# A change to a kernel

A Trainium2 kernel in raw Bass. Each change is traced through the code before it is run; then its result is given, and at the end why.

## The inputs

From the reference program:

~~~python
kernel_name = 'mk_gnn_ffn_d1_gnn_r8_351ed9'
~~~

The reference program's inputs, by name, type and shape:

~~~text
x: float32 [6250, 256]
src: int32 [206250]
dst: int32 [206250]
L0_gnn_W: float32 [4, 256, 64]
L0_gnn_a_src: float32 [4, 64]
L0_gnn_a_dst: float32 [4, 64]
L0_ffn_gate_w: float32 [256, 16]
L0_ffn_gate_b: float32 [16]
L0_ffn_w1: float32 [16, 256, 512]
L0_ffn_b1: float32 [16, 512]
L0_ffn_w2: float32 [16, 512, 256]
L0_ffn_b2: float32 [16, 256]
L0_ffn_gamma: float32 [256]
L0_ffn_beta: float32 [256]
~~~

## The kernel

This version passes the check below. Parts that the changes do not touch are left out, as marked.

~~~python
from contextlib import ExitStack
import concourse.bass as bass
from concourse import mybir
F32 = mybir.dt.float32
I32 = mybir.dt.int32
BF16 = mybir.dt.bfloat16
ALU = mybir.AluOpType
ACT = mybir.ActivationFunctionType
AX = mybir.AxisListType
P = 128
G = 4
RING = 8
# ... lines 13 to 20 left out
BATCH = 3
TINY = 1e-30
RMAX = bass.bass_isa.ReduceOp.max
# ... lines 24 to 29 stand in the diff
    counted = rounds is None
    if counted:
        rounds = (count - head - tail) // unroll
    def peeled(i):
        for stage, lag in stages:
            if 0 <= i - lag and (not counted or i - lag < count):
                stage(i - lag, (i - lag) % unroll, (i - lag) // unroll)
    for i in range(head):
        peeled(i)
    with eng.Fori(0, rounds) as r:
        for u in range(unroll):
            for stage, lag in stages:
                at = head + u - lag
                stage(r * unroll + at, at % unroll, r + at // unroll)
    if counted:
        for i in range(head + rounds * unroll, count + last):
            peeled(i)
        return
    for i in range(last):
        for stage, lag in stages:
# ... lines 50 to 55 stand in the diff
    N, D = out.shape
    HEADS, DH = a_src.shape
    EXPERTS, _, F = w1.shape
    TOP = 2
    NT = -(-N // P)
    REST = N - (NT - 1) * P
    KD = D // P
    FC = F // P
    ROW = D + HEADS
# ... lines 65 to 70 stand in the diff
    FULL_CHUNKS = E // P
    KEPT = NT - 1 - 32
    DR, HEAD = 4, 12
    MOST = (N * TOP + EXPERTS * (P - 1)) // P
    TILES = HEAD + -(-(MOST - HEAD) // DR) * DR
    assert N * TOP // P > HEAD
# ... lines 77 to 81 left out
    def sem(name):
        return nc.alloc_semaphore(name=name)
# ... lines 84 to 89 left out
    with whole:
# ... lines 91 to 102 left out
        iota_f = sb(attention, "iota_f", [P, 512])
# ... lines 104 to 112 left out
        visit_base = sb(graph, "visit_base", [P, VISITS])
        visit_tile = sb(graph, "visit_tile", [1, VISITS], I32)
        visit_group = sb(graph, "visit_group", [1, VISITS], I32)
        visit_word = sb(graph, "visit_word", [1, VISITS], I32)
# ... lines 117 to 119 left out
        BULK = 6
        def bulk_rstd(step, stats, at, ready):
# ... lines 122 to 127 left out
            nc.vector.scalar_tensor_tensor(out=a, in0=b, scalar=1.0 / D, in1=a, op0=ALU.mult, op1=ALU.add).then_inc(ready, 1)
        def stepper(eng, semaphore, base=0):
            count = [0]
            def step(instruction):
                count[0] += 1
                instruction.then_inc(semaphore, 1)
                eng.wait_ge(semaphore, base + count[0])
            return step
        apart = sem("apart")
# ... lines 137 to 139 left out
        PART = (NT - 1) // XC
# ... lines 141 to 155 left out
        with ExitStack() as ctx:
# ... lines 157 to 183 left out
            def _(sp):
# ... lines 185 to 227 left out
            def _(act):
# ... lines 229 to 236 left out
                def root(part, at):
                    act.wait_ge(a_var, part + 1)
                    nc.scalar.activation(rstd[:, at], ln_tmp[:, 0, at], ACT.Sqrt, bias=eps_col[:, 0:1]).then_inc(a_root, 1)
# ... lines 240 to 256 left out
            def _(pool):
# ... lines 258 to 260 left out
                nc.gpsimd.iota(iota_i[:, :], [[1, 512]], base=0, channel_multiplier=0).then_inc(a_const, 1)
                nc.gpsimd.iota(iota_pi[:, :], [[1, 1]], base=0, channel_multiplier=1).then_inc(a_const, 1)
                pool.wait_ge(a_identz, 1)
                nc.gpsimd.affine_select(out=ident[:, :], in_=ident[:, :], compare_op=ALU.not_equal, fill=1.0,
                                        base=0, pattern=[[-1, P]], channel_multiplier=1).then_inc(a_const, 1)
                def arrive(part):
                    pool.wait_ge(a_x[part], 16)
                    pool.sem_inc(a_arrived, 1)
                def arrive_turned(pieces):
                    for i in pieces:
                        pool.wait_ge(a_xT[i], 16)
                        pool.sem_inc(a_turned, 1)
# ... lines 273 to 289 left out
            def _(dve):
# ... lines 291 to 296 left out
                for k in range(2):
                    nc.vector.tensor_tensor(wprod[:, k, :, :], wcat[:, :, 0:D], over(rows_bc[:, k * D:(k + 1) * D].unsqueeze(1), [P, KD, D]),
                                            ALU.mult).then_inc(a_wprod, 1)
# ... lines 300 to 303 left out
                def centre(c):
                    dve.wait_ge(a_sums, 1)
                    nc.vector.scalar_tensor_tensor(out=centred[:, c, :], in0=psW[:, 0:D + 2 * HEADS], scalar=-1.0 / D, in1=wcat[:, c, :],
                                                   op0=ALU.mult, op1=ALU.add).then_inc(a_centred, 1)
# ... lines 308 to 325 left out
                def next_part(t, s, r):
# ... lines 327 to 347 left out
                def find_spread(i, lo, hi):
# ... lines 349 to 351 left out
                    nc.vector.tensor_scalar(spread[:, i, HEADS:SH], spread[:, i, SH:SH + HEADS], -1.0, None, ALU.mult).then_inc(a_spread, 1)
                def aside(t, s, r):
# ... lines 354 to 362 left out
                    if t == TABLES + 3:
# ... lines 364 to 367 left out
                        nc.vector.tensor_scalar(below[:, 0, 0:VISITS], iota_f[:, 0:VISITS], thr[:, 2:3], None, ALU.is_ge).then_inc(a_ge, 1)
                        nc.vector.tensor_scalar(below[:, 1, 0:GROUPS], iota_f[:, 0:GROUPS], thr[:, 1:2], None, ALU.is_gt).then_inc(a_ge, 1)
                    if t == TABLES + 6:
                        dve.wait_ge(a_cnt, 2)
                        step(nc.vector.tensor_scalar(visit_base[:, :], psA[1][:, 0:VISITS], -float(P), None, ALU.mult))
                        step(nc.vector.tensor_copy(visit_tile[:, :], psA[1][0:1, 0:VISITS]))
                        step(nc.vector.scalar_tensor_tensor(out=visit_group[:, :], in0=psA[1][0:1, 0:VISITS], scalar=-1.0,
                                                            in1=iota_f[0:1, 0:VISITS], op0=ALU.mult, op1=ALU.add))
                        step(nc.vector.tensor_scalar(visit_slot[:, :], visit_group[:, :], RING - 1, None, ALU.bitwise_and))
# ... lines 377 to 382 stand in the diff
                    if t == EARLY + 5:
                        dve.wait_ge(a_edges[0], 16)
                        step(nc.vector.tensor_scalar(dst_mod[:, :], dst_raw[:, :], P - 1, None, ALU.bitwise_and))
                        nc.vector.tensor_copy(dst_mod_h[:, :], dst_mod[:, :]).then_inc(a_mod, 1)
                pipeline(dve, NT, PART, PART, [(next_part, 0), (aside, 0), (copy_es, 3)], tail=PART + 1)
# ... lines 388 to 394 left out
                nc.vector.tensor_scalar(npass_i[:, :], npass_f[:, 1:2], float(PASSES_MAX), None, ALU.min).then_inc(a_passes, 1)
# ... lines 396 to 399 left out
            def _(pe):
# ... lines 401 to 405 left out
                def aside(t, s, r):
# ... lines 407 to 411 left out
                    if t == TABLES + 4:
                        pe.wait_ge(a_ge, 2)
                        nc.tensor.matmul(psA[1][:, 0:VISITS], ones[0:NT, :], below[0:NT, 0, 0:VISITS], start=True, stop=True).then_inc(a_cnt, 1)
                        nc.tensor.matmul(psA[2][:, 0:GROUPS], ones[0:NT, :], below[0:NT, 1, 0:GROUPS], start=True, stop=True).then_inc(a_cnt, 1)
# ... lines 416 to 430 left out
        nc.all_engine_barrier()
        b_vstep = sem("b_vstep")
        b_pstep = sem("b_pstep"); b_nodes = sem("b_nodes")
# ... lines 434 to 440 stand in the diff
        b_fstep = sem("b_fstep"); b_rden = sem("b_rden"); b_scaled = sem("b_scaled"); b_added = sem("b_added")
        b_stats = sem("b_stats"); b_var = sem("b_var")
        SETTLED = 3 * PART
# ... lines 444 to 449 stand in the diff
            decided = sb(ctx, "decided", [P, NT, HEADS])
            pass_tmp = sb(ctx, "pass_tmp", [P, NT, HEADS])
            passes_left = sb(ctx, "passes_left", [P, 32])
            rden_b = pass_tmp
            stats_b = decided[:, :, :].rearrange("p t h -> p (t h)")[:, 0:PART * 6].rearrange("p (t c) -> p t c", c=6)
            ring = sb(ctx, "ring", [P, RING, G, ROW])
            es_edge = sb(ctx, "es_edge", [P, 4, G, HEADS])
            S = xs[:, KEPT:KEPT + 2 * SR, :].rearrange("p (s o) c -> p s (o c)", o=2).rearrange("p s (g e) -> p s g e", g=G)
            ST = xs[:, KEPT + 2 * SR:KEPT + 4 * SR, :].rearrange("p (s o) c -> p s (o c)", o=2)
            dst_bc = sb(ctx, "dst_bc", [P, RING, G * P], BF16)
            earg = sb(ctx, "earg", [P, 4, 3, G * HEADS])
            msg = sb(ctx, "msg", [P, SR, G, ROW])
            psE = [ps(ctx, f"psEb{i}") for i in range(SR // 2)]
            psM = [ps(ctx, f"psMb{i}") for i in range(2)]
            psP = [ps(ctx, f"psPb{i}") for i in range(2)]
            def dest_of(s):
                return psE[s // 2][:, (s % 2) * G * SH:(s % 2 + 1) * G * SH]
            block = ctx.enter_context(nc.Block())
            @block.sync
            def _(sp):
                npass = sp.value_load(npass_i[0:1, 0:1], min_val=1, max_val=PASSES_MAX)
                with sp.Fori(0, npass) as k:
# ... lines 472 to 516 stand in the diff
                            nc.gpsimd.indirect_dma_start(ring[:, s, c, :], None, z_table,
# ... lines 518 to 538 stand in the diff
                                                      over(level[:, :].unsqueeze(1), [P, NT, HEADS]), ALU.add))
                    pass_step(nc.vector.scalar_tensor_tensor(out=pass_tmp[:, :, :], in0=pass_tmp[:, :, :], scalar=SLOPE,
                                                             in1=pass_tmp[:, :, :], op0=ALU.mult, op1=ALU.max))
                    pass_step(nc.vector.scalar_tensor_tensor(out=nodes[:, :, HEADS:SH], in0=decided[:, :, :], scalar=FAR,
                                                             in1=pass_tmp[:, :, :], op0=ALU.mult, op1=ALU.add))
# ... lines 544 to 546 left out
                    pass_step(nc.vector.tensor_scalar(passes_left[:, 2:3], passes_left[:, 1:2], -1.0, 1.0, ALU.mult, ALU.add))
                    for h in range(HEADS):
                        nc.vector.tensor_tensor(acc[:, :, h * DH:(h + 1) * DH], acc[:, :, h * DH:(h + 1) * DH],
# ... lines 550 to 601 stand in the diff
                            nc.vector.tensor_scalar(at, at, passes_left[:, 1:2], passes_left[:, 2:3], ALU.mult, ALU.add).then_inc(b_rden, 1)
# ... lines 603 to 669 stand in the diff
                    def weight(v, s, r):
                        n = v - CLOSED - 1 if isinstance(v, int) else -1
# ... lines 672 to 711 stand in the diff
        c_root = sem("c_root"); c_gate = sem("c_gate"); c_xn = sem("c_xn"); c_xT_ps = sem("c_xT_ps")
        c_xT = sem("c_xT"); c_log_ps = sem("c_log_ps"); c_log = sem("c_log"); c_gap = sem("c_gap")
        c_exp = sem("c_exp"); c_strict = sem("c_strict"); c_taken = sem("c_taken"); c_rank = sem("c_rank")
        c_b1 = sem("c_b1"); c_b1_ps = sem("c_b1_ps"); c_iota = sem("c_iota");
        c_valid = sem("c_valid"); c_saved = [sem(f"c_saved{i}") for i in range(4)]
        c_slot = sem("c_slot"); c_low = sem("c_low"); c_eq = sem("c_eq"); c_by_tile = sem("c_by_tile")
        c_x = [sem(f"c_x{i}") for i in range(3)]
        c_past = sem("c_past"); c_past_ps = sem("c_past_ps")
        c_by_part = sem("c_by_part"); c_listed = sem("c_listed")
        with ExitStack() as ctx:
# ... lines 722 to 734 left out
            total = sb(ctx, "total", [P, EXPERTS, NT])
            upto = sb(ctx, "upto", [P, EXPERTS, NT])
            resets = sb(ctx, "resets", [P, EXPERTS, NT])
            reverse_i = sb(ctx, "reverse_i", [P, EXPERTS], I32)
            reverse = sb(ctx, "reverse", [P, EXPERTS])
# ... lines 740 to 745 left out
            iota_h = sb(ctx, "iota_h", [P, P], BF16)
            tile_h = sb(ctx, "tile_h", [P, NT], BF16)
# ... lines 748 to 763 left out
            def _(sp):
                for i, lo in enumerate((KEPT, 2 * PART, 3 * PART)):
                    hi = (i + 2) * PART
                    sp.dma_start(xs[:, lo:hi, :], x[:, lo:hi, :]).then_inc(c_x[i], 16)
# ... lines 768 to 777 left out
            def _(pool):
                nc.gpsimd.iota(reverse_i[:, :], [[-1, EXPERTS]], base=EXPERTS, channel_multiplier=0).then_inc(c_iota, 1)
                nc.gpsimd.memset(valid[:, :], 1.0).then_inc(c_valid, 1)
                pool.wait_ge(c_valid, 1)
                nc.gpsimd.affine_select(out=valid[:, NT - 1:NT], in_=valid[:, NT - 1:NT], compare_op=ALU.is_ge, fill=0.0,
                                        base=REST - 1, pattern=[[0, 1]], channel_multiplier=-1).then_inc(c_iota, 1)
                nc.gpsimd.affine_select(out=strict[:, :], in_=ones[:, :], compare_op=ALU.is_gt, fill=0.0,
                                        base=0, pattern=[[1, P]], channel_multiplier=-1).then_inc(c_strict, 1)
                for landed in c_x:
                    pool.wait_ge(landed, 16)
                    pool.sem_inc(c_arrived, 1)
                for n, (k, lo, hi) in enumerate(LISTS):
# ... lines 790 to 792 left out
                    nc.gpsimd.tensor_tensor(high[:, n % LR, 0:hi - lo, 0, :], high[:, n % LR, 0:hi - lo, 2, :],
                                            over(tile_h[:, lo:hi].unsqueeze(2), [P, hi - lo, TILES]), ALU.mult).then_inc(c_by_tile, 1)
            @block.scalar
            def _(act):
                def root(part, at):
                    if not (isinstance(part, int) and part == 0):
                        act.wait_ge(c_var, part)
                    nc.scalar.activation(rstd[:, at], ln_tmp[:, 0, at], ACT.Sqrt, bias=eps_col[:, 0:1]).then_inc(c_root, 1)
# ... lines 801 to 810 left out
                def weight(t, s, r):
# ... lines 812 to 830 left out
            def _(pe):
# ... lines 832 to 859 left out
                for n, (k, lo, hi) in enumerate(LISTS):
# ... lines 861 to 869 left out
                    rounds = (hi - lo - 2) // 4
# ... lines 871 to 877 left out
            def _(dve):
                step = stepper(dve, c_vstep)
                late = slice(SETTLED, NT)
# ... lines 881 to 883 left out
                def tile_stats(t):
                    nc.vector.bn_stats(stats[:, bass.ds(t, 1), :].rearrange("p o s -> p (o s)"),
                                       xs[:, bass.ds(t, 1), :].rearrange("p o c -> p (o c)")).then_inc(c_stats, 1)
# ... lines 887 to 899 stand in the diff
                    return n, slice(XC * PART, NT) if n == 1 else bass.ds((r + 1) * PART, PART)
                def add_sums(t, s, r):
                    static = isinstance(r, int)
                    if static and r >= XC or s % 2 or s >= 8:
                        return
                    n, _ = part_of(r)
                    if s == 0 and not (static and r == 0):
# ... lines 907 to 913 stand in the diff
                        return
                    at = bass.ds((r + 1) * PART + s // 2 * BATCH, BATCH)
                    nc.vector.tensor_tensor(xs[:, at, :], xs[:, at, :], acc[:, at, 0:D], ALU.add).then_inc(c_added, 1)
                def next_part(t, s, r):
                    static = isinstance(r, int)
# ... lines 919 to 921 left out
                    if s % 2 and s < 8 and (n == PART or s == 1):
                        dve.wait_ge(c_added, r * (PART // BATCH) + s // 2 + 1)
                        for u in range(s // 2 * BATCH, min(s // 2 * BATCH + BATCH, n)):
# ... lines 925 to 931 left out
                def norm(t, s, r):
                    if not early(t, 4):
                        dve.wait_ge(c_xT_ps, t - 3)
                        dve.wait_ge(c_saved[s % 4], 16 * (r * (PART // 4) + s // 4))
                    nc.vector.tensor_scalar(xn[:, s % 4, :], xs[:, bass.ds(t, 1), :].rearrange("p o c -> p (o c)"),
                                            mean[:, bass.ds(t, 1)], rstd[:, bass.ds(t, 1)],
                                            ALU.subtract, ALU.mult).then_inc(c_xn, 1)
                def keep_logit(t, s, r):
# ... lines 940 to 946 stand in the diff
                for k in range(TOP):
                    step(nc.vector.tensor_reduce(top[:, k, :], logits[:, :, :], AX.X, ALU.max))
                    step(nc.vector.tensor_tensor(work[:, :, :], logits[:, :, :], over(top[:, k, :].unsqueeze(2), wide), ALU.is_equal))
                    step(nc.vector.tensor_tensor(work[:, :, :], work[:, :, :], rev, ALU.mult))
                    step(nc.vector.tensor_reduce(best[:, :], work[:, :, :], AX.X, ALU.max))
                    step(nc.vector.tensor_tensor(hot[:, k, :, :], rev, over(best[:, :].unsqueeze(2), wide), ALU.is_equal))
                    if k < TOP - 1:
                        step(nc.vector.scalar_tensor_tensor(out=logits[:, :, :], in0=hot[:, k, :, :], scalar=-FAR,
                                                            in1=logits[:, :, :], op0=ALU.mult, op1=ALU.add))
                nc.vector.tensor_tensor(gap[:, 0, :], top[:, 1, :], top[:, 0, :], ALU.subtract).then_inc(c_gap, 1)
                step(nc.vector.tensor_tensor(taken[:, :, :], hot[:, 0, :, :], hot[:, 1, :, :], ALU.add))
                nc.vector.tensor_tensor(taken[:, :, :], taken[:, :, :], over(valid[:, :].unsqueeze(2), wide), ALU.mult).then_inc(c_taken, 1)
# ... lines 959 to 987 left out
                nc.vector.tensor_scalar(past[:, :], iota_f[0:EXPERTS, 0:TILES], own_end[:, 0:1], None, ALU.is_ge).then_inc(c_past, 1)
# ... lines 989 to 1036 left out
        with ExitStack() as ctx:
# ... lines 1038 to 1050 left out
            def _(sp):
# ... lines 1052 to 1060 left out
            def _(pool):
                def fetch(j, s, r):
# ... lines 1063 to 1065 left out
                    pool.sem_inc(apart, 1)
                    nc.gpsimd.indirect_dma_start(rows_sb[:, s, :], None, norm_rows,
                                                 bass.IndirectOffsetOnAxis(ap=src_sb[:, s, :], axis=0)).then_inc(d_rows[s], 16)
                def put(j, s, r):
                    pool.wait_ge(d_y, j + 1)
                    pool.wait_ge(d_dst, j + 1)
                    pool.sem_inc(apart, 1)
                    nc.gpsimd.indirect_dma_start(pair_rows, bass.IndirectOffsetOnAxis(ap=dst_sb[:, s, :], axis=0),
                                                 y_sb[:, s, :], None).then_inc(d_stored[s], 16)
                rounds = load_rounds(pool)
                pipeline(pool, None, DR, HEAD, [(fetch, 0), (put, DR + 2)], rounds=rounds)
                for s in range(DR):
                    pool.wait_ge(d_stored[s], rounds * 16 + 16 * (HEAD // DR))
                pool.sem_inc(d_done, 1)
            @block.tensor
            def _(pe):
# ... lines 1082 to 1109 left out
            def _(act):
# ... lines 1111 to 1120 left out
                def relu(j, s, r):
# ... lines 1122 to 1125 left out
                    for f in range(FC):
                        last = nc.scalar.activation(hid[:, s % 2, f, :], psH[s % 2][:, f * P:(f + 1) * P], ACT.Relu,
                                                    bias=b1T[:, bass.ds(e, 1), f:f + 1].rearrange("p o f -> p (o f)"))
# ... lines 1129 to 1131 left out
            def _(dve):
# ... lines 1133 to 1164 left out
        with ExitStack() as ctx:
# ... lines 1166 to 1171 left out
            def _(act):
                def root(t, s, r):
                    act.wait_ge(e_var, t + 1)
                    nc.scalar.activation(mv[:, s, 8:9], mv[:, s, 7:8], ACT.Sqrt, bias=eps_col[:, 0:1]).then_inc(e_root, 1)
# ... lines 1176 to 1185 left out
            def _(pe):
# ... lines 1187 to 1199 left out
            def _(dve):
# ... lines 1201 to 1203 left out
                def variance(t, s, r):
                    dve.wait_ge(e_sum, t + 1)
                    dve.sem_inc(apart, 1)
# ... lines 1207 to 1210 left out
                def scale(t, s, r):
                    if not early(t, ER):
                        dve.wait_ge(e_out[s], 16 * r)
                    nc.vector.scalar_tensor_tensor(out=y[:, s, :], in0=psS[s % DG][:, 0:D], scalar=mv[:, s, 6:7], in1=affine[:, 0:D],
                                                   op0=ALU.subtract, op1=ALU.mult).then_inc(e_fin, 1)
# ... lines 1216 to 1218 left out
            def _(pool):
                def spread_second(t, s, r):
                    if not early(t, DG):
                        pool.wait_ge(e_ps, t - DG + 1)
                    nc.gpsimd.tensor_tensor(diag[:, s % DG, 1, :], ident[:, :], over(share[:, 1, bass.ds(t, 1)], [P, P]), ALU.mult).then_inc(e_diag2, 1)
# ... lines 1224 to 1229 left out
            def _(sp):
# ... lines 1231 to 1252 left out
def kernel(**inputs):
# ... lines 1254 to 1280 left out
    for name, a in laid.items():
        a = _np.ascontiguousarray(a)
        arrays[f"in_{name}_dram"] = a
        args.append(nc.dram_tensor(f"in_{name}_dram", a.shape, _mybir.dt.from_np(a.dtype), kind="ExternalInput").ap())
# ... lines 1285 to 1288 left out
~~~

## The check

Each version is built for the chip and then run in the instruction-level simulator with its race detector on. The run must end, and the outputs must be finite and agree with the reference within bounds. A version can fail by a data race, a semaphore race, a deadlock, NaN or inf, wrong values, a read of memory that it has not written, or a refusal by the build. The simulator fills memory that was never written with NaN and refuses most reads of bytes that still belong to an earlier tile. The race detector takes semaphore waits and drains, with what follows from them, as order. Queue order serves between TensorE's matmuls and transposes, except in the row-tile case below; on another engine it does not order a compute instruction's write after an earlier compute instruction's read, whatever the distance. It also counts as data races, when nothing orders them, two engines on one PSUM bank and 32-partition quadrant, reads included; two matmuls from different row tiles of one tiling mode into one bank and quadrant; and two Pool instructions in which different Q7 cores both read or both write the same 16 partitions, the cores being counted from each operand's start partition. A wait on an engine's compute instruction covers its earlier compute instructions. Most reads of SBUF or PSUM bytes last written under another tensor's name are refused, padding included.

## Change 1, to the kernel above

~~~diff
--- before.py
+++ after.py
@@ -24,6 +24,7 @@
 PAD_DST = 1 << 20
 AHEAD = 6
 ZR = 12
+SOON = AHEAD + 1
 def pipeline(eng, count, unroll, head, stages, tail=0, rounds=None):
     last = max(lag for _, lag in stages)
     head = -(-head // unroll) * unroll
@@ -50,6 +51,12 @@
             if i < lag:
                 at = head + i - lag
                 stage(rounds * unroll + at, at % unroll, rounds + at // unroll)
+def written_out(count, unroll, stages):
+    for i in range(count + max(lag for _, lag in stages)):
+        for stage, lag in stages:
+            v = i - lag
+            if 0 <= v < count:
+                stage(v, v % unroll, v // unroll)
 def early(item, depth):
     return isinstance(item, int) and item < depth
 def gnn_moe_kernel(nc, E, x, x_turned, src_cols, dst_cols, dst_flat, dst_last, W, a_src, a_dst, gate_w, gate_b, w1, b1, w2, b2, gamma, beta, out):
@@ -65,6 +72,8 @@
     CHUNKS = -(-E // P)
     GROUPS = -(-CHUNKS // G)
     assert GROUPS * G * P > E
+    TILE_SPAN = 1 << (NT - 1).bit_length()
+    assert GROUPS * RING * TILE_SPAN < 1 << 24
     FULL = E // (G * P)
     VISITS = FULL + NT
     BLOCKS = -(-CHUNKS // P)
@@ -377,6 +386,8 @@
                         step(nc.vector.tensor_copy(visit_word[:, :], visit_slot[:, :]))
                         step(nc.vector.scalar_tensor_tensor(out=visit_word[:, MSG_TO_ACC:VISITS], in0=visit_tile[:, 0:VISITS - MSG_TO_ACC],
                                                             scalar=float(RING), in1=visit_slot[:, MSG_TO_ACC:VISITS], op0=ALU.mult, op1=ALU.add))
+                        step(nc.vector.scalar_tensor_tensor(out=visit_word[:, 0:VISITS - SOON], in0=visit_group[:, SOON:VISITS],
+                                                            scalar=float(RING * TILE_SPAN), in1=visit_word[:, 0:VISITS - SOON], op0=ALU.mult, op1=ALU.add))
                         step(nc.vector.memset(group_free[:, 0:RING], 0))
                         step(nc.vector.tensor_tensor(group_free[:, RING - 1:GROUPS + 1], psA[2][0:1, 0:GROUPS - RING + 2],
                                                      iota_f[0:1, 0:GROUPS - RING + 2], ALU.add))
@@ -434,7 +445,7 @@
         b_landed = [sem(f"b_landed{i}") for i in range(RING)]
         b_group = sem("b_group");
         PAIRED, PAIRS = RING // 2, -(-GROUPS // 2)
-        b_dst = [sem(f"b_dst{i}") for i in range(PAIRED)]; b_rows = sem("b_rows"); b_begun = sem("b_begun")
+        b_dst = [sem(f"b_dst{i}") for i in range(PAIRED)]; b_rows = sem("b_rows"); b_over = sem("b_over"); b_go = sem("b_go")
         b_S = sem("b_S"); b_ST = sem("b_ST")
         b_dest = sem("b_dest"); b_estep = sem("b_estep"); b_arg = sem("b_arg"); b_p = sem("b_p")
         b_msg = sem("b_msg"); b_sum = sem("b_sum"); b_acc = sem("b_acc"); b_es = sem("b_es")
@@ -444,6 +455,8 @@
         CLOSED = VISITS - 1 - (NT - SETTLED)
         assert CLOSED >= 0 and CLOSED + 11 >= 2 * 8 + (VISITS - 2 * 8) // 8 * 8
         SH = 2 * HEADS
+        PASS_STEPS = 8
+        FIN_STEPS = 2 + BULK - 1
         SR = 8
         with ExitStack() as ctx:
             nodes = sb(ctx, "nodes", [P, NT, SH])
@@ -472,45 +485,51 @@
                     def uses(s):
                         return len(range(s, GROUPS, RING))
                     def relay(g, s, r):
-                        sp.wait_ge(b_landed[s], 16 * G * (k * uses(s) + r + 1))
+                        sp.wait_ge(b_landed[s], 16 * G * (r + 1))
                         sp.nop().then_inc(b_group, 1)
                     def load_pair(g, at):
                         sp.dma_start(dst_bc[:, 2 * at:2 * at + 2, :].rearrange("p o f -> p (o f)"),
                                      over(dst_rows[bass.ds(g * (G * P), 2 * G * P)].unsqueeze(0), [P, 2 * G * P])).then_inc(b_dst[at], 16)
                     def replace_pair(g, at):
                         done = sp.value_load(group_free[0:1, bass.ds(g + 1, 1)], min_val=1, max_val=VISITS)
-                        sp.wait_ge(b_ST, k * VISITS + done)
+                        sp.wait_ge(b_ST, done)
                         load_pair(g, at)
                     def relay_pair(at, r):
-                        sp.wait_ge(b_dst[at], 16 * (k * len(range(at, PAIRS, PAIRED)) + r + 1))
+                        sp.wait_ge(b_dst[at], 16 * (r + 1))
                         sp.nop().then_inc(b_rows, 1)
-                    sp.wait_ge(b_begun, k + 1)
                     for at in range(PAIRED):
                         load_pair(2 * at, at)
                     for at in range(PAIRED - 1):
                         relay_pair(at, 0)
-                    rounds = GROUPS // RING - 1
-                    with sp.Fori(0, rounds) as r:
-                        for s in range(RING):
-                            if s % 2 == 0:
-                                relay_pair((s // 2 - 1) % PAIRED, r + (s > 0))
-                            relay(r * RING + s, s, r)
-                            if s % 2:
-                                replace_pair((r + 1) * RING + s - 1, s // 2)
-                    for g in range(rounds * RING, GROUPS):
+                    for g in range(GROUPS):
                         pair = g // 2 + PAIRED - 1
                         if g % 2 == 0 and pair < PAIRS:
                             relay_pair(pair % PAIRED, pair // PAIRED)
                         relay(g, g % RING, g // RING)
                         if g % 2 and g // 2 + PAIRED < PAIRS:
                             replace_pair(g + RING - 1, g // 2 % PAIRED)
+                    for s in range(RING):
+                        sp.wait_ge(b_landed[s], 16 * G * uses(s))
+                    for at in range(PAIRED):
+                        sp.wait_ge(b_dst[at], 16 * len(range(at, PAIRS, PAIRED)))
+                    for done, total in ((b_group, GROUPS), (b_rows, PAIRS), (b_S, VISITS), (b_ST, VISITS), (b_dest, VISITS), (b_estep, 3 * VISITS),
+                                        (b_arg, VISITS), (b_p, VISITS), (b_msg, VISITS + 1), (b_sum, VISITS), (b_acc, VISITS), (b_es, VISITS),
+                                        (b_fstep, FIN_STEPS), (b_rden, 1), (b_scaled, SETTLED), (b_added, PART // BATCH), (b_stats, PART),
+                                        (b_var, 1), (b_pstep, PASS_STEPS), (b_nodes, 1)):
+                        sp.wait_ge(done, total)
+                    sp.wait_ge(b_over, 4 * k + 4)
+                    sp.sem_inc(apart, 1)
+                    for done in (*b_landed, *b_dst, b_group, b_rows, b_S, b_ST, b_dest, b_estep, b_arg, b_p, b_msg, b_sum, b_acc, b_es,
+                                 b_fstep, b_rden, b_scaled, b_added, b_stats, b_var, b_pstep, b_nodes):
+                        sp.sem_clear(done)
+                    sp.sem_inc(b_go, 1)
             @block.gpsimd
             def _(pool):
                 npass = pool.value_load(npass_i[0:1, 0:1], min_val=1, max_val=PASSES_MAX)
                 with pool.Fori(0, npass) as k:
                     def gather(g, s, r):
                         done = pool.value_load(group_free[0:1, bass.ds(g, 1)], min_val=0, max_val=VISITS)
-                        pool.wait_ge(b_msg, k * VISITS + done + 1)
+                        pool.wait_ge(b_msg, done + 1)
                         pool.sem_inc(apart, 1)
                         for c in range(G):
                             at = src_idx[:, g * G + c:g * G + c + 1]
@@ -518,21 +537,21 @@
                                                          bass.IndirectOffsetOnAxis(ap=at, axis=0)).then_inc(b_landed[s], 16)
                     for g in range(GROUPS):
                         gather(g, g % RING, g // RING)
+                    pool.sem_inc(b_over, 1)
+                    pool.wait_ge(b_go, k + 1)
             @block.vector
             def _(dve):
                 step = stepper(dve, b_vstep)
-                dve.sem_inc(b_msg, 1)
                 step(nc.vector.tensor_copy(nodes[:, :, 0:HEADS], esed[:, :, HEADS:SH]))
                 step(nc.vector.tensor_copy(passes_left[:, 0:1], npass_i[:, :]))
                 npass = dve.value_load(npass_i[0:1, 0:1], min_val=1, max_val=PASSES_MAX)
                 with dve.Fori(0, npass) as k:
-                    dve.sem_inc(b_begun, 1)
-                    PASS_STEPS = 8
+                    dve.sem_inc(b_msg, 1)
                     made = [0]
                     def pass_step(instruction):
                         made[0] += 1
                         instruction.then_inc(b_pstep, 1)
-                        dve.wait_ge(b_pstep, k * PASS_STEPS + made[0])
+                        dve.wait_ge(b_pstep, made[0])
                     den = acc[:, :, D:ROW]
                     pass_step(nc.vector.tensor_scalar(decided[:, :, :], den, DECIDED, None, ALU.is_ge))
                     pass_step(nc.vector.tensor_tensor(pass_tmp[:, :, :], esed[:, :, HEADS:SH],
@@ -550,52 +569,53 @@
                                                        over(decided[:, :, h:h + 1], [P, NT, DH]), ALU.mult)
                     assert made[0] == PASS_STEPS
                     nc.vector.tensor_tensor(den, den, decided[:, :, :], ALU.mult).then_inc(b_nodes, 1)
-                    dve.wait_ge(b_nodes, k + 1)
+                    dve.wait_ge(b_nodes, 1)
                     dve.sem_inc(apart, 1)
-                    base = k * VISITS
                     def make_ST(v, s, r):
-                        group = dve.value_load(visit_group[0:1, bass.ds(v, 1)], min_val=0, max_val=GROUPS - 1)
+                        if early(v, SOON):
+                            group = dve.value_load(visit_group[0:1, v:v + 1], min_val=0, max_val=GROUPS - 1)
+                        else:
+                            group = (word[0] >> (RING * TILE_SPAN).bit_length() - 1).with_bounds(min_val=0, max_val=GROUPS - 1)
                         slot = group & (RING - 1)
-                        dve.wait_ge(b_rows, k * PAIRS + (group >> 1) + 1)
+                        dve.wait_ge(b_rows, (group >> 1) + 1)
                         if not early(v, SR):
-                            dve.wait_ge(b_dest, base + v - SR + 1)
+                            dve.wait_ge(b_dest, v - SR + 1)
                         nc.vector.tensor_scalar(ST[:, s, :], dst_bc[:, bass.ds(slot, 1), :].rearrange("p o f -> p (o f)"), iota_p[:, 0:1], None, ALU.is_equal).then_inc(b_ST, 1)
                     def one_hot(v, s, r):
-                        dve.wait_ge(b_p, base + v + 1)
+                        dve.wait_ge(b_p, v + 1)
                         if not early(v, SR):
-                            dve.wait_ge(b_sum, base + v - SR + 1)
+                            dve.wait_ge(b_sum, v - SR + 1)
                         nc.vector.tensor_tensor(S[:, s, :, :], over(iota_f[:, 0:P].unsqueeze(1), [P, G, P]),
                                                 over(psP[s % 2][:, G * HEADS:G * HEADS + G].unsqueeze(2), [P, G, P]), ALU.is_equal).then_inc(b_S, 1)
                     def e_add(v, s, r):
-                        dve.wait_ge(b_es, base + v + 1)
+                        dve.wait_ge(b_es, v + 1)
                         both = v + 2 - s % 2
-                        dve.wait_ge(b_dest, base + (min(both, VISITS) if isinstance(v, int) else both))
+                        dve.wait_ge(b_dest, (min(both, VISITS) if isinstance(v, int) else both))
                         dest = dest_of(s).rearrange("p (g c) -> p g c", g=G)
                         nc.vector.tensor_tensor(earg[:, s % 4, 0, :].rearrange("p (g h) -> p g h", g=G),
                                                 es_edge[:, s % 4, :, :], dest[:, :, 0:HEADS], ALU.add).then_inc(b_estep, 1)
                     def e_lrelu(v, s, r):
-                        dve.wait_ge(b_estep, 3 * base + 3 * v + 1)
+                        dve.wait_ge(b_estep, 3 * v + 1)
                         nc.vector.scalar_tensor_tensor(out=earg[:, s % 4, 1, :], in0=earg[:, s % 4, 0, :], scalar=SLOPE,
                                                        in1=earg[:, s % 4, 0, :], op0=ALU.mult, op1=ALU.max).then_inc(b_estep, 1)
                     def e_shift(v, s, r):
-                        dve.wait_ge(b_estep, 3 * base + 3 * v + 2)
+                        dve.wait_ge(b_estep, 3 * v + 2)
                         dest = dest_of(s).rearrange("p (g c) -> p g c", g=G)
                         nc.vector.tensor_tensor(earg[:, s % 4, 2, :].rearrange("p (g h) -> p g h", g=G),
                                                 earg[:, s % 4, 1, :].rearrange("p (g h) -> p g h", g=G),
                                                 dest[:, :, HEADS:SH], ALU.subtract).then_inc(b_estep, 1)
                     def e_clamp(v, s, r):
-                        dve.wait_ge(b_estep, 3 * base + 3 * v + 3)
+                        dve.wait_ge(b_estep, 3 * v + 3)
                         nc.vector.tensor_scalar(earg[:, s % 4, 0, :], earg[:, s % 4, 2, :], 0.0, None, ALU.min).then_inc(b_arg, 1)
-                    FIN_STEPS = 2 + BULK - 1
                     settled = [0]
                     def fin_step(instruction):
                         settled[0] += 1
                         instruction.then_inc(b_fstep, 1)
-                        dve.wait_ge(b_fstep, k * FIN_STEPS + settled[0])
+                        dve.wait_ge(b_fstep, settled[0])
                     def settle(v, s, r):
                         n = v - CLOSED if isinstance(v, int) else -1
                         if n == 0:
-                            dve.wait_ge(b_acc, base + CLOSED + 1)
+                            dve.wait_ge(b_acc, CLOSED + 1)
                             at = rden_b[:, 0:SETTLED, :]
                             fin_step(nc.vector.tensor_scalar(at, acc[:, 0:SETTLED, D:ROW], TINY, None, ALU.max))
                             fin_step(nc.vector.reciprocal(at, at))
@@ -603,67 +623,70 @@
                         m = n - 3
                         if 0 <= m < PART // BATCH:
                             at = slice(m * BATCH, (m + 1) * BATCH)
-                            dve.wait_ge(b_scaled, k * SETTLED + at.stop)
+                            dve.wait_ge(b_scaled, at.stop)
                             nc.vector.scalar_tensor_tensor(out=xs[:, at, :], in0=acc[:, at, 0:D], scalar=passes_left[:, 1:2], in1=xs[:, at, :],
                                                            op0=ALU.mult, op1=ALU.add).then_inc(b_added, 1)
                         m = n - 4
                         if 0 <= m < PART // BATCH:
-                            dve.wait_ge(b_added, k * (PART // BATCH) + m + 1)
+                            dve.wait_ge(b_added, m + 1)
                             for t in range(m * BATCH, (m + 1) * BATCH):
                                 nc.vector.bn_stats(stats_b[:, t, :], xs[:, t, :]).then_inc(b_stats, 1)
                         if n == 5 + PART // BATCH:
-                            dve.wait_ge(b_stats, k * PART + PART)
+                            dve.wait_ge(b_stats, PART)
                             bulk_rstd(fin_step, stats_b, slice(0, PART), b_var)
                             assert settled[0] == FIN_STEPS
                     word = [None]
                     def look_up(v, s, r):
-                        word[0] = dve.value_load(visit_word[0:1, bass.ds(v, 1)], min_val=0, max_val=RING * NT - 1)
+                        word[0] = dve.value_load(visit_word[0:1, v:v + 1], min_val=0, max_val=GROUPS * RING * TILE_SPAN - 1)
                     def message(v, s, r):
                         slot = word[0] & (RING - 1)
-                        dve.wait_ge(b_p, base + v + 1)
+                        dve.wait_ge(b_p, v + 1)
                         nc.vector.tensor_tensor(msg[:, s, :, 0:D].rearrange("p g (h d) -> p g h d", h=HEADS),
                                                 ring[:, bass.ds(slot, 1), :, 0:D].rearrange("p o g (h d) -> p (o g) h d", h=HEADS),
                                                 over(psP[s % 2][:, 0:G * HEADS].rearrange("p (g h) -> p g h", g=G).unsqueeze(3),
                                                      [P, G, HEADS, DH]), ALU.mult).then_inc(b_msg, 1)
                     def accumulate(v, s, r):
                         if isinstance(v, int) and v + MSG_TO_ACC >= VISITS:
-                            tile = dve.value_load(visit_tile[0:1, bass.ds(v, 1)], min_val=0, max_val=NT - 1)
+                            tile = dve.value_load(visit_tile[0:1, v:v + 1], min_val=0, max_val=NT - 1)
                         else:
-                            tile = (word[0] >> (RING.bit_length() - 1)).with_bounds(min_val=0, max_val=NT - 1)
-                        dve.wait_ge(b_sum, base + v + 1)
+                            tile = ((word[0] >> (RING.bit_length() - 1)) & (TILE_SPAN - 1)).with_bounds(min_val=0, max_val=NT - 1)
+                        dve.wait_ge(b_sum, v + 1)
                         if not early(v, 1):
-                            dve.wait_ge(b_acc, base + v)
+                            dve.wait_ge(b_acc, v)
                         at = acc[:, bass.ds(tile, 1), :].rearrange("p o c -> p (o c)")
                         nc.vector.tensor_tensor(at, at, psM[s % 2][:, 0:ROW], ALU.add).then_inc(b_acc, 1)
-                    pipeline(dve, VISITS, SR, 2 * SR, [(settle, 11), (look_up, AHEAD + 1), (e_add, AHEAD), (make_ST, 0), (e_lrelu, AHEAD),
+                    written_out(VISITS, SR, [(settle, 11), (look_up, AHEAD + 1), (e_add, AHEAD), (make_ST, 0), (e_lrelu, AHEAD),
                                                        (accumulate, AHEAD + 1 + MSG_TO_ACC), (e_shift, AHEAD), (one_hot, AHEAD + 1),
                                                        (e_clamp, AHEAD), (message, AHEAD + 1)])
-                    dve.wait_ge(b_acc, base + VISITS)
-                    dve.wait_ge(b_scaled, k * SETTLED + SETTLED)
-                    dve.wait_ge(b_var, k + 1)
+                    dve.wait_ge(b_acc, VISITS)
+                    dve.wait_ge(b_scaled, SETTLED)
+                    dve.wait_ge(b_var, 1)
+                    dve.sem_inc(b_over, 1)
+                    dve.wait_ge(b_go, k + 1)
             @block.scalar
             def _(act):
                 npass = act.value_load(npass_i[0:1, 0:1], min_val=1, max_val=PASSES_MAX)
                 with act.Fori(0, npass) as k:
-                    base = k * VISITS
+                    held = []
                     def locate(v, s, r):
-                        group = act.value_load(visit_group[0:1, bass.ds(v, 1)], min_val=0, max_val=GROUPS - 1)
+                        group = held.pop(0)
                         if not early(v, 2):
-                            act.wait_ge(b_msg, base + v)
+                            act.wait_ge(b_msg, v)
                         nc.scalar.activation(psP[s % 2][:, G * HEADS:G * HEADS + G], dst_col[:, bass.ds(group * G, G)], ACT.Identity,
-                                             bias=visit_base[:, bass.ds(v, 1)])
+                                             bias=visit_base[:, v:v + 1])
                     def open_group(v, s, r):
-                        group = act.value_load(visit_group[0:1, bass.ds(v, 1)], min_val=0, max_val=GROUPS - 1)
+                        group = act.value_load(visit_group[0:1, v:v + 1], min_val=0, max_val=GROUPS - 1)
+                        held.append(group)
                         slot = group & (RING - 1)
-                        act.wait_ge(b_group, k * GROUPS + group + 1)
+                        act.wait_ge(b_group, group + 1)
                         if not early(v, 4):
-                            act.wait_ge(b_arg, base + v - 3)
+                            act.wait_ge(b_arg, v - 3)
                         nc.scalar.copy(es_edge[:, s % 4, :, :],
                                        ring[:, bass.ds(slot, 1), :, D:ROW].rearrange("p o g h -> p (o g) h")).then_inc(b_es, 1)
                     def exponent(v, s, r):
-                        act.wait_ge(b_arg, base + v + 1)
+                        act.wait_ge(b_arg, v + 1)
                         if not early(v, SR):
-                            act.wait_ge(b_sum, base + v - SR + 1)
+                            act.wait_ge(b_sum, v - SR + 1)
                         nc.scalar.activation(msg[:, s, :, D:ROW], earg[:, s % 4, 0, :].rearrange("p (g h) -> p g h", g=G),
                                              ACT.Exp)
                         nc.scalar.activation(psP[s % 2][:, 0:G * HEADS], earg[:, s % 4, 0, :], ACT.Exp).then_inc(b_p, 1)
@@ -672,40 +695,43 @@
                         if not 0 <= n < SETTLED // BATCH:
                             return
                         if n == 0:
-                            act.wait_ge(b_rden, k + 1)
+                            act.wait_ge(b_rden, 1)
                         for t in range(n * BATCH, (n + 1) * BATCH):
                             for h in range(HEADS):
                                 at = acc[:, t, h * DH:(h + 1) * DH]
                                 last = nc.scalar.activation(at, at, ACT.Copy, scale=rden_b[:, t, h:h + 1])
                             last.then_inc(b_scaled, 1)
-                    pipeline(act, VISITS, SR, 2 * SR, [(open_group, AHEAD + 2), (locate, AHEAD + 3), (exponent, AHEAD + 3), (weight, 12)])
+                    written_out(VISITS, SR, [(open_group, AHEAD + 2), (locate, AHEAD + 3), (exponent, AHEAD + 3), (weight, 12)])
+                    act.sem_inc(b_over, 1)
+                    act.wait_ge(b_go, k + 1)
             @block.tensor
             def _(pe):
                 npass = pe.value_load(npass_i[0:1, 0:1], min_val=1, max_val=PASSES_MAX)
                 with pe.Fori(0, npass) as k:
-                    base = k * VISITS
-                    pe.wait_ge(b_nodes, k + 1)
+                    pe.wait_ge(b_nodes, 1)
                     pe.sem_inc(apart, 1)
                     def destination(v, s, r):
-                        tile = pe.value_load(visit_tile[0:1, bass.ds(v, 1)], min_val=0, max_val=NT - 1)
-                        pe.wait_ge(b_ST, base + v + 1)
+                        tile = pe.value_load(visit_tile[0:1, v:v + 1], min_val=0, max_val=NT - 1)
+                        pe.wait_ge(b_ST, v + 1)
                         if s % 2 == 0 and not early(v, SR):
-                            pe.wait_ge(b_arg, base + v - SR + 2)
+                            pe.wait_ge(b_arg, v - SR + 2)
                         for c in range(G):
                             last = nc.tensor.matmul(dest_of(s)[:, c * SH:(c + 1) * SH], ST[:, s, c * P:(c + 1) * P],
                                                     nodes[:, bass.ds(tile, 1), :].rearrange("p o c -> p (o c)"),
                                                     start=True, stop=True)
                         last.then_inc(b_dest, 1)
                     def weigh(v, s, r):
-                        pe.wait_ge(b_msg, base + v + 2)
-                        pe.wait_ge(b_S, base + v + 1)
+                        pe.wait_ge(b_msg, v + 2)
+                        pe.wait_ge(b_S, v + 1)
                         if not early(v, 2):
-                            pe.wait_ge(b_acc, base + v - 1)
+                            pe.wait_ge(b_acc, v - 1)
                         for c in range(G):
                             last = nc.tensor.matmul(psM[s % 2][:, 0:ROW], S[:, s, c, :], msg[:, s, c, :],
                                                     start=c == 0, stop=c == G - 1)
                         last.then_inc(b_sum, 1)
-                    pipeline(pe, VISITS, SR, 2 * SR, [(destination, 0), (weigh, AHEAD + 1)])
+                    written_out(VISITS, SR, [(destination, 0), (weigh, AHEAD + 1)])
+                    pe.sem_inc(b_over, 1)
+                    pe.wait_ge(b_go, k + 1)
         graph.close()
         c_bulk = sem("c_bulk"); c_rden = sem("c_rden"); c_scaled = sem("c_scaled"); c_arrived = sem("c_arrived")
         c_added = sem("c_added"); c_vstep = sem("c_vstep"); c_stats = sem("c_stats"); c_var = sem("c_var")
@@ -887,13 +913,19 @@
                 def invert(part, at, part_step):
                     dve.wait_ge(c_root, part + 1)
                     part_step(nc.vector.reciprocal(rstd[:, at], rstd[:, at]))
-                dve.wait_ge(c_iota, 2)
-                step(nc.vector.tensor_copy(reverse[:, :], reverse_i[:, :]))
-                step(nc.vector.tensor_copy(iota_h[:, :], iota_f[:, 0:P]))
-                step(nc.vector.tensor_scalar(tile_h[:, :], iota_f[:, 0:NT], 1.0, None, ALU.add))
-                step(nc.vector.memset(resets[:, :, :], 1.0))
-                step(nc.vector.memset(resets[:, :, 0:1], 0.0))
                 invert(0, first, step)
+                def setup(t, s, r):
+                    if not isinstance(r, int) or r:
+                        return
+                    if s == 4:
+                        step(nc.vector.tensor_copy(iota_h[:, :], iota_f[:, 0:P]))
+                        nc.vector.tensor_scalar(tile_h[:, :], iota_f[:, 0:NT], 1.0, None, ALU.add)
+                    if s == 6:
+                        step(nc.vector.memset(resets[:, :, :], 1.0))
+                        nc.vector.memset(resets[:, :, 0:1], 0.0)
+                    if s == 9:
+                        dve.wait_ge(c_iota, 2)
+                        step(nc.vector.tensor_copy(reverse[:, :], reverse_i[:, :]))
                 stepping = [None]
                 def part_of(r):
                     n = 1 if isinstance(r, int) and r == XC - 1 else PART
@@ -907,7 +939,7 @@
                         dve.wait_ge(c_arrived, (min(r + 1, len(c_x)) if static else r + 1))
                         dve.wait_ge(c_scaled, NT - SETTLED)
                     if static and r == 0 and s // 2 * BATCH + BATCH > KEPT - PART >= s // 2 * BATCH:
-                        dve.wait_ge(c_arrived, 1)
+                        dve.wait_ge(c_x[0], 16)
                     if n == 1:
                         if s == 0:
                             nc.vector.tensor_tensor(xs[:, NT - 1, :], xs[:, NT - 1, :], acc[:, NT - 1, 0:D], ALU.add).then_inc(c_added, 1)
@@ -940,7 +972,7 @@
                     dve.wait_ge(c_log_ps, t + 1)
                     nc.vector.tensor_tensor(logits[:, bass.ds(t, 1), :].rearrange("p o e -> p (o e)"), psL[s % 2][:, 0:EXPERTS],
                                             gate_row[:, :], ALU.add).then_inc(c_log, 1)
-                pipeline(dve, NT, PART, PART, [(add_sums, 0), (norm, 0), (next_part, 0), (keep_logit, 3)], tail=PART + 1)
+                pipeline(dve, NT, PART, PART, [(add_sums, 0), (norm, 0), (next_part, 0), (setup, 0), (keep_logit, 3)], tail=PART + 1)
                 dve.wait_ge(c_log, NT)
                 rev = over(reverse[:, :].unsqueeze(1), [P, NT, EXPERTS])
                 wide = [P, NT, EXPERTS]
~~~

### Trace

1. Hunks in order.
- `SOON = 7` and `written_out` are new.
- `TILE_SPAN` is added, with a 2^24 assert.
- `visit_word` gets a third field from `visit_group`.
- `b_begun` goes; `b_over` and `b_go` arrive; `PASS_STEPS` and `FIN_STEPS` move up.
- SP: the `k` terms go, the rounds loop is written out, and waits on totals, clears and `b_go` are added.
- Pool: the `k` term goes; DVE, ACT and PE: `base` goes and loops are written out; each of the four ends with a `b_over` increment and a `b_go` wait.
- DVE `make_ST` takes its group from `word`; ACT keeps groups in `held`.
- Phase c: the constants move into `setup`, and one `c_arrived` wait becomes `c_x[0]`.

2. Word packing. Old word: slot in bits 0..2, plus 8 * tile. For an example NT of 49, `(48).bit_length()` is 6, so `TILE_SPAN` is 64 and the new factor 512. The assert keeps the largest word below 2^24. The Trainium skill on the Vector engine says integers are converted to fp32 and are exact only below 2^24, so the sum is exact. Shapes: `visit_word[0:VISITS-7]` against `visit_group[7:VISITS]`, equal. The in-place operand is the same element range, and the preceding write went through `step`, which waits. `visit_group` was written two or more steps earlier. Closed.

3. Decoding. `word[0] >> (RING * TILE_SPAN).bit_length() - 1`: minus binds tighter than the shift, and 512 has bit length 10, so the shift is 9. Tile: shift 3, mask 63. For words below index `MSG_TO_ACC` the tile field is zero and unused, since `accumulate` has not begun.

4. Does `make_ST` see the right word? In iteration i the order is `look_up(i-7)` and then `make_ST(i)`. At i=6 it is early and loads directly. At i=7 `look_up(0)` has run, and word 0 holds group 7. At i=VISITS-1 the word is VISITS-8, the last index the new line writes. At i=VISITS, `make_ST` stops while `look_up` continues; those words have no group field, and only slot and tile are taken. `accumulate(v)` runs with `look_up(v+MSG_TO_ACC)`, whose tile field is tile[v]; past the end it uses the direct load. Right in all ranges.

5. `held` on ACT. Iteration 8: append group 0; `locate(-1)` is skipped. Iteration 9: append group 1, pop group 0 for `locate(0)`. Last: iteration VISITS+8 pops group VISITS-1. At most two are held, and the list ends empty.

6. SP written out. Relays up front: pairs 0..2. At g=0, pair 3; at g=2, pair 4 with index 0, r=1. In total PAIRS relays, equal to the waited total. At g=1: `replace_pair(8, 0)` reads `group_free[9]`, as the old form `(r+1)*8+s-1` gave for r=0, s=1. At g=9: group 16, index 0, the old r=1 case. The bound `g//2+4 < PAIRS` gives g+7 <= GROUPS-1, so index g+8 is within GROUPS+1 entries. A deadlock would need a relay moved behind a replacement; the order relay_pair, relay, replace_pair is unchanged.

7. Are the totals exact? A total too high would hang SP.
- `b_pstep` 8, by `assert made[0] == PASS_STEPS`. `b_nodes` 1.
- `b_msg`: one `sem_inc` per pass plus VISITS. The increment moved inside the loop, matching the clear.
- `b_estep` three per visit; `b_arg`, `b_p`, `b_sum`, `b_acc`, `b_es`, `b_S`, `b_ST` and `b_dest` one per visit.
- `b_fstep`: 2 plus BULK-1 = 7, asserted. `b_var` 1, `b_rden` 1.
- `b_scaled`: with PART=12, SETTLED=36, n in 0..11 gives 36. ACT reaches n = NT-SETTLED-1 = 12, enough.
- `b_added` 4 and `b_stats` 12; `settle` reaches n=13, past 9.
- `b_landed[s]`: 4 DMAs of 16 per group. `b_dst[at]`: 16 per pair.
All agree with the increments.

8. Clears. Could a clear meet a late increment? Each cleared semaphore is first waited at its full total. Could it precede another engine's wait? DVE, ACT, PE and Pool each raise `b_over` after their last wait, and SP waits for 4k+4; no engine can raise it twice before `b_go`. For k=1, value 8 needs all four again. `b_go` and `b_over` are never cleared. Every engine that increments or waits in the next pass first waits `b_go >= k+1`; SP is the clearing queue itself. `b_vstep` is used only before the loop. A semaphore race finds no gap.

9. Removed `b_begun`. It protected `dst_bc` from reload before the previous pass's `ST` reads. Now SP waits `b_ST >= VISITS` before its next pass. In pass 0 the bytes are new after `all_engine_barrier`, and DVE's opening copies write `nodes` and `passes_left` only.

10. Cross-pass reuse without `base`. `early` items skip waits: `es_edge` slots 0..3, `psP`, `psE`, `psM`, `msg`, `S`, `ST`. In pass 1 ACT's first `es_edge` write follows `b_go`, which follows SP's wait on `b_estep` total, hence the reads. PE's first `psE` write follows `b_arg` total; its first `psM` write follows `b_acc` total. `acc` scaling by ACT ends at the `b_scaled` total before DVE multiplies it again. PSUM banks too are handed over through `b_go`.

11. Phase c. `setup` acts only for int r equal to 0, at s=4, 6, 9. With PART 12 all occur in the head; loop trips have a register r, tail trips a nonzero r. PART itself is in a left-out line; the printed s<8 batches of three allow up to 12. `c_vstep` counts once, in emission order. `resets` whole memset is waited before its column memset. The column memset and `tile_h` carry no increment: does a reader outrun them? Later `step` waits on the same engine cover them, and Pool's list work depends on routing computed after `c_log`; its exact wait is left out. `reverse` waits `c_iota` 2 before copying, and DVE reads `valid` only after that too.

12. `wait_ge(c_x[0], 16)` guards tiles KEPT..2*PART directly; the DMA's full 16 marks landing, as the Trainium skill on DMA says. Its only increment is that one DMA, so Pool waiting there as well is harmless.

13. Build. New operands are int32 SBUF rows on DVE, legal. `sem_clear` on SP and one net extra semaphore: the total of semaphores and of registers cannot be formed from printed lines. `held` keeps at most two values; Pool already had written-out loads.

14. Forecast: no certain fault is found. The riskiest new access is the early reuse of ring, `es_edge` and PSUM after the clears, closed by the waits on totals with `sp.wait_ge(b_over, 4 * k + 4)` and each engine's `wait_ge(b_go, k + 1)`. Remaining doubt lies in resource limits and left-out waits.

Verdict before the run: it passes the check (chance of passing: 82 in 100).

### Result

The version failed with a semaphore race.

~~~text
SemaphoreRace: Pool (I-71452) drains, which waits for semaphore $108  to reach 3200, the software DGE's count for the DMAs it queued on it, but the semaphore is at 0 after being decremented or cleared without a dma_reset: on hardware Pool is still waiting (dma_reset the semaphore before clearing it).
~~~

## Trying a fix

The message says that Pool, at a drain, waits for $108 to reach 3200, the count of the software DMAs queued on it, but finds 0 after a clear without `dma_reset`. Among the cleared semaphores only `b_landed` is raised by Pool's DMAs, in `gather`. Each group adds 16 * G = 64 to its slot's semaphore, so 3200 is 50 groups. SP waits for `16 * G * uses(s)`, then the new loop over `(*b_landed, *b_dst, ...)` runs `sp.sem_clear(done)`. All data has landed, but Pool's own count is untouched and its drain can no longer be satisfied. The repair must keep these semaphores rising across passes, so `relay` needs its `k` term again, and the total wait gets one too. No printed line shows how `dma_reset` is called. `b_dst` is raised by SP's DMAs, and `d_rows` and `d_stored` are never cleared.

~~~diff
--- before.py
+++ after.py
@@ -486,5 +486,5 @@
                         return len(range(s, GROUPS, RING))
                     def relay(g, s, r):
-                        sp.wait_ge(b_landed[s], 16 * G * (r + 1))
+                        sp.wait_ge(b_landed[s], 16 * G * (k * uses(s) + r + 1))
                         sp.nop().then_inc(b_group, 1)
                     def load_pair(g, at):
@@ -510,5 +510,5 @@
                             replace_pair(g + RING - 1, g // 2 % PAIRED)
                     for s in range(RING):
-                        sp.wait_ge(b_landed[s], 16 * G * uses(s))
+                        sp.wait_ge(b_landed[s], 16 * G * (k * uses(s) + uses(s)))
                     for at in range(PAIRED):
                         sp.wait_ge(b_dst[at], 16 * len(range(at, PAIRS, PAIRED)))
@@ -520,5 +520,5 @@
                     sp.wait_ge(b_over, 4 * k + 4)
                     sp.sem_inc(apart, 1)
-                    for done in (*b_landed, *b_dst, b_group, b_rows, b_S, b_ST, b_dest, b_estep, b_arg, b_p, b_msg, b_sum, b_acc, b_es,
+                    for done in (*b_dst, b_group, b_rows, b_S, b_ST, b_dest, b_estep, b_arg, b_p, b_msg, b_sum, b_acc, b_es,
                                  b_fstep, b_rden, b_scaled, b_added, b_stats, b_var, b_pstep, b_nodes):
                         sp.sem_clear(done)
~~~

Pool's count and the semaphore now rise together, so its drain can be met. In pass k slot s starts at 64 * k * uses(s), since the previous total was waited for before `b_go`; the waits are therefore exact, as in the passing kernel. The new risk is register use, because the written-out relays each form a value from `k`. A hidden objection to clearing `b_dst`, or another fault after this drain, remains possible, but a pass is likelier. Chance of passing: 80 in 100.

The patched version passed the check.

The run confirms that keeping `b_landed` out of the clear, with `k` in both waits, removes the race; it does not test the hunks singly, and the patched version was not run on a chip. The patch cures the fault. It gives up per-pass targets for this one family. "The repair must keep these semaphores rising across passes" was too strict: the message names a `dma_reset` before the clear as another way, which was not tried. "`d_rows` and `d_stored` are never cleared" is shown for the printed lines only, so for left-out lines it is a guess.

## Why change 1 failed

By the message, the rule is that Pool's drain compares a semaphore with the software DGE's own count of what it queued there, and a clear without a `dma_reset` leaves that count standing. Landed data does not change this. Before the change `b_landed` was not cleared in the printed lines, and `relay` waited for a target that grew with `k * uses(s)`. Harm on a chip rests on the message alone.

The trace in hindsight. Step 8 went wrong in its conclusion, "A semaphore race finds no gap". Its premise, "Each cleared semaphore is first waited at its full total", is true of the printed code but does not make the clear of `b_landed` allowed. It treated `b_landed` like the engine semaphores and took the printed `wait_ge` lines as the only waits. Whether the software DGE keeps a count that a Pool drain later compares was not asked.

Step 7 counted "4 DMAs of 16 per group" correctly, but that shows only that landing is complete. Step 14 left the remaining doubt to "resource limits and left-out waits", while the clear that failed stands in printed lines. Step 11 says that `PART` is in a left-out line, but `PART = (NT - 1) // XC` is printed; this has no part in the fault.

The printed code showed the difference: `*b_landed` is raised by `nc.gpsimd.indirect_dma_start`, `*b_dst` by `sp.dma_start`, and no `dma_reset` stands beside `sp.sem_clear(done)`. The patched version still clears `*b_dst` and passes.

To carry over. When a change replaces growing semaphore targets by per-pass clears, sort the cleared semaphores by who raises them. One that counts DMAs queued by Pool's software DGE needs, as the message puts it, a `dma_reset` before the clear if a later Pool drain waits for its count, even when all its DMAs have landed; or let it keep growing, as the patched version does, while its total stays at most 65,535.
